# A change to a kernel

A Trainium2 kernel in raw Bass. Each change is traced through the code before it is run; then its result is given, and at the end why.

## The inputs

From the reference program:

~~~python
kernel_name = 'mk_metaformer_d2_conv_nchw256_r4_a414dd'
~~~

The reference program's inputs, by name, type and shape:

~~~text
x: float32 [8, 64, 16, 16]
L0_conv_w_off: float32 [27, 64, 3, 3]
L0_conv_b_off: float32 [27]
L0_conv_w: float32 [64, 64, 3, 3]
L0_conv_b: float32 [64]
L0_conv_gamma: float32 [64]
L0_conv_beta: float32 [64]
L0_conv_run_mean: float32 [64]
L0_conv_run_var: float32 [64]
L0_ffn_U_i: float32 [64, 64]
L0_ffn_V_i: float32 [64, 64]
L0_ffn_b_i: float32 [64]
L0_ffn_U_f: float32 [64, 64]
L0_ffn_V_f: float32 [64, 64]
L0_ffn_b_f: float32 [64]
L0_ffn_U_c: float32 [64, 64]
L0_ffn_V_c: float32 [64, 64]
L0_ffn_b_c: float32 [64]
L0_ffn_U_o: float32 [64, 64]
L0_ffn_V_o: float32 [64, 64]
L0_ffn_b_o: float32 [64]
L1_conv_offset_w: float32 [27, 64, 3, 3]
L1_conv_offset_b: float32 [27]
L1_conv_dcn_w: float32 [64, 64, 3, 3]
L1_ffn_router_w: float32 [8, 64]
L1_ffn_w1: float32 [8, 682, 64]
L1_ffn_w2: float32 [8, 64, 682]
L1_ffn_w3: float32 [8, 682, 64]
~~~

## The kernel

This version passes the check below. Parts that the changes do not touch are left out, as marked.

~~~python
from contextlib import ExitStack
import concourse.bass as bass
from concourse import mybir
F32 = mybir.dt.float32
F16 = mybir.dt.float16
I32 = mybir.dt.int32
ALU = mybir.AluOpType
ACT = mybir.ActivationFunctionType
AX = mybir.AxisListType
B, C, H, W = 8, 64, 16, 16
T = H * W
BQ = B // 2
COLS = BQ * T
P = 2 * C
TAPS = 9
OFF = 3 * TAPS
PW = W + 2
PADN = PW * PW
NP = 6
KG = 3
MATS = 2 * TAPS * 2
TG = 4
NG = MATS // TG
LAG = 4
NEXT = LAG - 1
TL = 5
RING = 3
SR = 6
SSCALE = 1024.0
ZTOP = 8
STEPS = H * W
CHUNK = 256
E = 8
HID = 682
FT = HID // 128
REST = HID % 128
PAIRS = E // 2
PT = 2 * FT + 1
PH = PT * 128
W2B = PT + 1
W13K = 2 * PAIRS * PH // CHUNK
W2K = PAIRS * W2B * C // CHUNK
PAIRK = 2 * PH // CHUNK + W2B * C // CHUNK
MAX0 = 4
POWER = MAX0 + W13K + W2K
SPLIT = (POWER + 16, POWER + 30 + 2 * PAIRK)
MLAG = 3
MR = 4
KTOP = 14
XSCALE = 256.0
ZSCALE = 2.0 ** (ZTOP - KTOP) / XSCALE
WTOP = 14
HSCALE = 2.0 ** 15 / (2 * C) ** 2
NCH = 4
CH = B * T // NCH
JJ = CH // 128
def build(nc, x, consts, conv_w, conv_b, sample_w, bn, lstm_u, lstm_v, lstm_b, router, w13, w2, out):
    with ExitStack() as ctx:
        def sb(name, shape, dt=F32):
            return ctx.enter_context(nc.sbuf_tensor(name, shape, dt))
        def sem(name):
            return ctx.enter_context(nc.semaphore(name))
        bank = [ctx.enter_context(nc.psum_tensor(f"bank{i}", [P, 512], F32)) for i in range(8)]
        tent_c = sb("tent_c", [P, 2, 2, TAPS, 16])
        ident = sb("ident", [P, P])
        mean_w = sb("mean_w", [P, P])
        rank_c = sb("rank_c", [P, E])
        xs = sb("xs", [P, COLS])
        xn = sb("xn", [P, COLS])
        xc = sb("xc", [P, COLS])
        sq = sb("sq", [P, COLS])
        pad = [sb(f"pad{p}", [P, PADN]) for p in range(2)]
        convw = [sb(f"convw{l}", [P, 2, NP, OFF]) for l in range(2)]
        convb = sb("convb", [OFF, 2])
        samw = [sb(f"samw{l}", [P, TAPS * C]) for l in range(2)]
        samp = [sb(f"samp{l}", [P, 2, TAPS * C], F16) for l in range(2)]
        flat = [sb(f"flat{p}", [P, T], F16) for p in range(2)]
        bnp = sb("bnp", [P, 6])
        bnw = sb("bnw", [P, 6])
        om = sb("om", [OFF, T])
        omt = [sb(f"omt{p}", [P, 2, OFF]) for p in range(2)]
        sig = [sb(f"sig{p}", [P, 2, TAPS]) for p in range(2)]
        dist = sb("dist", [P, 2, 2 * TAPS, 16])
        far = sb("far", [P, 2, 2 * TAPS, 16])
        tent = [sb(f"tent{p}", [P, 2, 2 * TAPS, 16]) for p in range(2)]
        tentx = [sb(f"tentx{p}", [P, 2, TAPS, 16]) for p in range(2)]
        st = [sb(f"st{p}", [P, 2, TAPS, 256]) for p in range(2)]
        spare = sb("spare", [P, 640])
        shi = sb("shi", [P, SR, TG, 128], F16)
        zw = [sb(f"zw{p}", [P, 2, TAPS, 2, C], F16) for p in range(2)]
        osb = sb("osb", [P, 2, 2, 2, C])
        cmax = sb("cmax", [P, 2])
        cpow = sb("cpow", [1, 3, 2])
        csc = sb("csc", [P, 2, 2])
        ores = sb("ores", [P, T])
        lu = sb("lu", [P, 2, 192])
        lv = sb("lv", [C, 192])
        lb = sb("lb", [1, 192])
        ones = sb("ones", [1, 128])
        hr = sb("hr", [C, 2 * W, B])
        scan_io = sb("scan_io", [C, 2, B, 4])
        cell = bank[7][0:C, 0:B * 4].rearrange("p (b k) -> p b k", k=4)
        tcell = sb("tcell", [C, B])
        tog = sb("tog", [C, B])
        hup = sb("hup", [P, 2, BQ, W])
        rw = sb("rw", [P, 2 * E])
        wmax = sb("wmax", [P, 2])
        wpart = sb("wpart", [P, W13K + W2K])
        wpow = sb("wpow", [1, 3, 2])
        wsc = sb("wsc", [P, 8])
        w13s = sb("w13s", [P, PAIRS, 2 * PH])
        wh = [sb(f"wh{q}", [P, 2 * PH], F16) for q in range(2)]
        wl = [sb(f"wl{q}", [P, 2 * PH], F16) for q in range(2)]
        w2f = sb("w2f", [P, PAIRS, W2B, C])
        w2p = [sb(f"w2p{q}", [P, W2B, 2, C], F16) for q in range(2)]
        hid = sb("hid", [P, MR, 512])
        def over(t, at, shape, dt=F32):
            n = 1
            for size in shape[1:]:
                n *= size
            flat = t.rearrange("p a b c -> p (a b c)")
            if dt == F16:
                return flat[:, at:at + n // 2].bitcast(F16)
            return flat[:, at:at + n]
        epsc = sb("epsc", [P, 3])
        dev = sb("dev", [P, 16])
        st0, st1 = st[0][:, :, :, :], st[1][:, :, :, :]
        xp = over(st0, 0, [P, 2 * COLS], F16)
        silu = over(st0, 1024, [P, 1024]).rearrange("p (u n) -> p u n", u=2)
        acc = over(st1, 0, [P, 2048]).rearrange("p (j h n) -> p j h n", j=8, h=2)
        slo = hid[:, 0:SR // 2, :].rearrange("p a b -> p (a b)").bitcast(F16) \
            .rearrange("p (s k n) -> p s k n", s=SR, k=TG)
        hh = zw[0][:, :, :, :, :].rearrange("p a b c d -> p (a b c d)")[:, 0:MR * 512] \
            .rearrange("p (u n) -> p u n", u=MR)
        hl = zw[1][:, :, :, :, :].rearrange("p a b c d -> p (a b c d)")[:, 0:MR * 512] \
            .rearrange("p (u n) -> p u n", u=MR)
        gt = xc[:, :].rearrange("p (k g e) -> p k g e", k=8, e=E)
        small = spare[:, 0:128].rearrange("p (k g) -> p k g", k=8)
        g1 = spare[:, 128:256].rearrange("p (j h e) -> p j h e", j=8, h=2)
        ge = spare[:, 256:320].rearrange("p (q j h k) -> p q j h k", q=2, j=8, h=2)
        def place(p, g):
            return (NG * p + g) % SR
        S = {}
        def s(name):
            if name not in S:
                S[name] = sem(name)
            return S[name]
        for l in range(2):
            for n in ("pads", "flat", "taps", "conv_done", "om_sb", "omt_ps", "omt_sb", "z_ps", "z_act",
                      "z_dve", "sig", "tent", "st_ready", "tr_done", "s_high", "s_low", "sz_done",
                      "dist", "far", "tents", "osb", "out_ps", "out_sb", "res"):
                s(f"c{l}_{n}")
        for l in range(4):
            for n in ("mean", "xc", "sq", "var", "sd", "rs", "rb", "rt", "xn"):
                s(f"n{l}_{n}")
        for n in ("ld_const", "ld_mean", "ld_x", "ld_conv", "ld_lstm", "ld_w13", "ld_late", "ld_w2",
                  "zero", "bn_a", "bn_d",
                  "c_max", "c_tr", "c_pow", "c_bc", "c_scale",
                  "w_part", "w_max", "w_tr", "w_pow", "w_bc", "w_scale", "w_fac", "w_high", "w_split", "w_stored", "l_scaled",
                  "l_gi", "l_o", "l_act", "l_oact", "l_c", "l_tc", "l_h", "l_hc", "l_up", "l_res", "l_init", "l_c0",
                  "m_w0", "m_w1", "m_high", "m_scaled", "m_parts", "m_log", "m_max", "m_exp", "m_sm", "m_ge",
                  "m_h", "m_silu", "m_hid", "m_hh", "m_hl", "m_zero", "m_y", "m_acc", "m_sum", "m_tr",
                  "m_out", "st_out"):
            s(n)
        def pixels(t, p0, p1, b4):
            return t[p0:p1, bass.ts(b4, T)]
        block = ctx.enter_context(nc.Block())
        @block.sync
        def _(sp):
            for hf in range(2):
                sp.dma_start(xs[hf * C:hf * C + C, :].rearrange("c (b t) -> c b t", b=BQ), x[hf])\
                    .then_inc(s("ld_x"), 16)
            sp.dma_start(convw[0][:, :, :, :], conv_w[0]).then_inc(s("ld_conv"), 16)
            sp.dma_start(convb[:, :], conv_b).then_inc(s("ld_conv"), 16)
            sp.dma_start(samw[0][:, :], sample_w[0]).then_inc(s("ld_conv"), 16)
            sp.dma_start(bnp[:, :], bn).then_inc(s("ld_conv"), 16)
            sp.dma_start(rank_c[:, :], consts[:, 2 * P:2 * P + E]).then_inc(s("ld_const"), 16)
            sp.dma_start(tent_c[:, :, :, :, :].rearrange("p a b c d -> p (a b c d)"),
                         consts[:, 2 * P + E:]).then_inc(s("ld_const"), 16)
            sp.dma_start(convw[1][:, :, :, :], conv_w[1]).then_inc(s("ld_conv"), 16)
            sp.dma_start(samw[1][:, :], sample_w[1]).then_inc(s("ld_late"), 16)
            sp.dma_start(lu[:, :, :], lstm_u).then_inc(s("ld_lstm"), 16)
            sp.dma_start(lv[:, :], lstm_v).then_inc(s("ld_lstm"), 16)
            sp.dma_start(lb[:, :], lstm_b).then_inc(s("ld_lstm"), 16)
            sp.dma_start(rw[:, :], router).then_inc(s("ld_late"), 16)
            for e in range(PAIRS):
                for hf in range(2):
                    sp.dma_start(w13s[hf * C:hf * C + C, e, :], w13[e]).then_inc(s("ld_w13"), 16)
            for e in range(PAIRS):
                sp.dma_start(w2f[:, e, :, :], w2[e]).then_inc(s("ld_w2"), 16)
            def parts(q):
                kept = w13s[:, 2 + q, :].bitcast(F16).rearrange("p (k n) -> p k n", k=2)
                kept2 = w2f[:, 2 + q, :, :].rearrange("p a c -> p (a c)").bitcast(F16)
                used2 = w2p[q][:, :, :, :].rearrange("p a k c -> p (a k c)")
                return ((kept[:, 0, :], wh[q][:, :]), (kept[:, 1, :], wl[q][:, :]), (kept2, used2))
            for q in range(2):
                sp.wait_ge(s("w_split"), q + 1)
                for kept, used in parts(q):
                    sp.dma_start(kept, used).then_inc(s("w_stored"), 16)
            for q in range(2):
                sp.wait_ge(s("w_stored"), 96)
                sp.wait_ge(s("m_h"), 2 * NCH * PT * (q + 1))
                sp.wait_ge(s("m_y"), NCH * (q + 1))
                for kept, used in parts(q):
                    sp.dma_start(used, kept).then_inc(s(f"m_w{q}"), 16)
            for q in range(2):
                sp.wait_ge(s("m_out"), q + 1)
                for hf in range(2):
                    sp.dma_start(out[hf][:, 2 * q:2 * q + 2, :],
                                 xs[hf * C:hf * C + C, q * 512:q * 512 + 512]
                                 .rearrange("c (b t) -> c b t", b=2)).then_inc(s("st_out"), 16)
            sp.wait_ge(s("st_out"), 64)
        @block.tensor
        def _(pe):
            def norm(l, ready, middle=None, end=None):
                for wait_sem, v in ready:
                    pe.wait_ge(s(wait_sem), v)
                for j in range(2):
                    nc.tensor.matmul(bank[j][:, :], mean_w[:, :], xs[:, j * 512:j * 512 + 512],
                                     start=True, stop=True).then_inc(s(f"n{l}_mean"), 1)
                for j in range(8):
                    if j % 4 == 0:
                        pe.wait_ge(s(f"n{l}_sq"), j // 4 + 1)
                    mm = nc.tensor.matmul(bank[2][:, 2 * j:2 * j + 2], sq[:, j * 128:j * 128 + 128],
                                          mean_w[:, 0:P:C], start=(j == 0), stop=True, skip_group_check=True)
                mm.then_inc(s(f"n{l}_var"), 1)
                if middle:
                    middle()
                pe.wait_ge(s(f"n{l}_rb"), 1)
                for j in range(8):
                    mm = nc.tensor.transpose(bank[j // 4][:, j % 4 * 128:j % 4 * 128 + 128],
                                             sq[:, j * 128:j * 128 + 128], ident[:, :])
                    if j % 4 == 3:
                        mm.then_inc(s(f"n{l}_rt"), 1)
                if end:
                    end()
            def conv(l):
                c = f"c{l}_"
                def offsets(m, half):
                    p = m % 2
                    if half == 0:
                        pe.wait_ge(s(c + "pads"), 2 * m + 2)
                        if m > 0:
                            pe.wait_ge(s(c + "omt_sb"), m)
                    img = pad[p][:, :].rearrange("p (y x) -> p y x", x=PW)
                    for j in range(half * NP // 2, (half + 1) * NP // 2):
                        ky, kx = j // 2, 2 * (j % 2)
                        mm = nc.tensor.matmul(bank[0][0:OFF, 0:T], convw[l][:, p, j, :],
                                              img[:, ky:ky + H, kx:kx + W], start=(j == 0), stop=(j == NP - 1))
                    if half == 1:
                        mm.then_inc(s(c + "conv_done"), 1)
                def turn_offsets(m):
                    pe.wait_ge(s(c + "om_sb"), m + 1)
                    for t in range(2):
                        mm = nc.tensor.transpose(bank[0][:, 256 + t * OFF:256 + (t + 1) * OFF],
                                                 om[:, t * 128:t * 128 + 128], ident[0:OFF, 0:OFF])
                    mm.then_inc(s(c + "omt_ps"), 1)
                def taps(m, half):
                    p = m % 2
                    pe.wait_ge(s(c + "flat"), 2 * m + 2)
                    if m + half > 0:
                        pe.wait_ge(s(c + "z_dve"), 4 * m + 2 * half)
                    src = flat[p][:, half * 128:half * 128 + 128]
                    for j, k0, k1 in ((0, 0, TL), (1, TL, TAPS)):
                        for part in range(2):
                            mm = nc.tensor.matmul(bank[1 + j][:, 0:(k1 - k0) * C], src,
                                                  samp[l][:, part, k0 * C:k1 * C],
                                                  start=(part == 0), stop=(part == 1))
                        mm.then_inc(s(c + "z_ps"), 1)
                def turn_weights(m, g):
                    last = TG * g + TG - 1
                    pe.wait_ge(s(c + "st_ready"), 6 * m + last // (2 * KG) + 1)
                    if NG * m + g >= RING:
                        pe.wait_ge(s(c + "s_low"), NG * m + g - RING + 1)
                    for k in range(TG):
                        t, tap, half = (TG * g + k) // 18, (TG * g + k) % 18 // 2, k % 2
                        mm = nc.tensor.transpose(bank[3 + g % RING][:, k * 128:k * 128 + 128],
                                                 st[m % 2][:, t, tap, half * 128:half * 128 + 128], ident[:, :])
                    mm.then_inc(s(c + "tr_done"), 1)
                def sums(m, h):
                    p = m % 2
                    pe.wait_ge(s(c + "s_low"), NG * m + h + 1)
                    if h == 0:
                        pe.wait_ge(s(c + "z_dve"), 4 * m + 4)
                        if m > 1 and p == 0:
                            pe.wait_ge(s(c + "osb"), m // 2)
                    for k in range(TG):
                        a = TG * h + k
                        t, tap, half = a // 18, a % 18 // 2, k % 2
                        lo = (2 * p + t) * 2 * C
                        for part in (shi, slo):
                            mm = nc.tensor.matmul(bank[6][:, lo:lo + 2 * C], part[:, place(p, h), k, :],
                                                  zw[p][:, half, tap, :, :].rearrange("p k c -> p (k c)"),
                                                  start=(p == 0 and a == 0 and part is shi), stop=(a % 18 == 17),
                                                  skip_group_check=True)
                    mm.then_inc(s(c + "sz_done"), 1)
                def turn(i):
                    pe.wait_ge(s(c + "osb"), i + 1)
                    if i > 0:
                        pe.wait_ge(s(c + "out_sb"), i)
                    for t in range(2):
                        for k in range(2):
                            mm = nc.tensor.matmul(bank[7][:, t * 128:t * 128 + 128],
                                                  osb[:, t, k, :, :].rearrange("p h c -> p (h c)"), ident[:, :],
                                                  start=(t == 0 and k == 0), stop=(k == 1), skip_group_check=True)
                    mm.then_inc(s(c + "out_ps"), 1)
# ... lines 307 to 337 left out
            def turn_max():
                pe.wait_ge(s("c_max"), 2)
                for k in range(2):
                    nc.tensor.transpose(bank[3][0:1, k * 128:k * 128 + 128], cmax[:, k:k + 1], ident[:, :])\
                        .then_inc(s("c_tr"), 1)
            def spread():
                pe.wait_ge(s("l_init"), 1)
                pe.wait_ge(s("c_pow"), 3)
                nc.tensor.matmul(bank[3][:, 256:258], ones[:, :], cpow[:, 2, :], start=True, stop=True)\
                    .then_inc(s("c_bc"), 1)
# ... lines 348 to 369 left out
            def largest_weights():
                pe.wait_ge(s("w_max"), 2)
                for k in range(2):
                    nc.tensor.transpose(bank[4][0:1, k * 128:k * 128 + 128], wmax[:, k:k + 1], ident[:, :])\
                        .then_inc(s("w_tr"), 1)
            def spread_scales():
                pe.wait_ge(s("w_pow"), 3)
                nc.tensor.matmul(bank[5][:, 0:2], ones[:, :], wpow[:, 2, :], start=True, stop=True)\
                    .then_inc(s("w_bc"), 1)
# ... lines 379 to 410 left out
            U = 2 * NCH * PT
            with pe.Fori(0, PAIRS // 2) as i:
                def first(u):
                    q, ch, k0 = u // (NCH * PT), u // PT % NCH, u % PT * 128
                    tok = slice(ch * CH, ch * CH + CH)
                    if u % (NCH * PT) == 0:
                        pe.wait_ge(s(f"m_w{q}"), 48 * i + 48)
                    pe.wait_ge(s("m_hid"), U * i + u + 1)
                    for k in range(2):
                        col = k * PH + k0
                        bk = bank[2 * k + u % 2]
                        nc.tensor.matmul(bk[:, :], wh[q][:, col:col + 128], xp[:, tok], start=True, stop=False)
                        nc.tensor.matmul(bk[:, :], wl[q][:, col:col + 128], xp[:, tok], start=False, stop=True)\
                            .then_inc(s("m_h"), 1)
# ... lines 425 to 453 left out
        def _(act):
            act.dma_start(mean_w[:, :], consts[:, 0:P]).then_inc(s("ld_mean"), 16)
            act.dma_start(ident[:, :], consts[:, P:2 * P]).then_inc(s("ld_mean"), 16)
            def norm(l, eps):
                for j in range(2):
                    col = slice(j * 512, j * 512 + 512)
                    act.wait_ge(s(f"n{l}_xc"), j + 1)
                    nc.scalar.activation(sq[:, col], xc[:, col], ACT.Square).then_inc(s(f"n{l}_sq"), 1)
                act.wait_ge(s(f"n{l}_var"), 1)
                nc.scalar.activation(dev[:, :], bank[2][:, 0:16], ACT.Sqrt, bias=epsc[:, eps:eps + 1])\
                    .then_inc(s(f"n{l}_sd"), 1)
            def conv(l):
                c = f"c{l}_"
                def pads(m):
                    p, b4 = m % 2, m // 2
                    own, other = C * p, C * (1 - p)
                    if m > 1:
                        act.wait_ge(s(c + "conv_done"), m - 1)
                    src = pixels(xn, own, own + C, b4).rearrange("c (y x) -> c y x", x=W)
                    for lo, x0 in ((own, 1), (other, 0)):
                        dst = pad[p][lo:lo + C, :].rearrange("c (y x) -> c y x", x=PW)
                        nc.scalar.copy(dst[:, 1:1 + H, x0:x0 + W], src).then_inc(s(c + "pads"), 1)
                def offsets(m):
                    act.wait_ge(s(c + "conv_done"), m + 1)
                    nc.scalar.activation(om[:, :], bank[0][0:OFF, 0:T], ACT.Identity,
                                         bias=convb[:, l:l + 1]).then_inc(s(c + "om_sb"), 1)
                def turned(m):
                    p = m % 2
                    if m > 1:
                        act.wait_ge(s(c + "tent"), m - 1)
                    act.wait_ge(s(c + "omt_ps"), m + 1)
                    nc.scalar.copy(omt[p][:, :, :].rearrange("p t k -> p (t k)"), bank[0][:, 256:256 + 2 * OFF])\
                        .then_inc(s(c + "omt_sb"), 1)
                    act.wait_ge(s(c + "omt_sb"), m + 1)
                    nc.scalar.activation(sig[p][:, :, :], omt[p][:, :, 2 * TAPS:OFF], ACT.Sigmoid)\
                        .then_inc(s(c + "sig"), 1)
                def tents(m):
                    act.wait_ge(s(c + "dist"), m + 1)
                    nc.scalar.activation(far[:, :, :, :], dist[:, :, :, :], ACT.Abs).then_inc(s(c + "far"), 1)
                    act.wait_ge(s(c + "far"), m + 1)
                    if m > 1:
                        act.wait_ge(s(c + "st_ready"), 6 * (m - 1))
                    nc.scalar.activation(tent[m % 2][:, :, :, :], far[:, :, :, :], ACT.Relu, scale=-1.0,
                                         bias=epsc[:, 2:3]).then_inc(s(c + "tents"), 1)
                def taps(m, half):
                    for j, k0, k1 in ((0, 0, TL), (1, TL, TAPS)):
                        act.wait_ge(s(c + "z_ps"), 4 * m + 2 * half + j + 1)
                        nc.scalar.activation(zw[m % 2][:, half, k0:k1, 0, :],
                                             bank[1 + j][:, 0:(k1 - k0) * C].rearrange("p (k c) -> p k c", c=C),
                                             ACT.Copy, scale=ZSCALE).then_inc(s(c + "z_act"), 1)
                def high(m, g):
                    act.wait_ge(s(c + "tr_done"), NG * m + g + 1)
                    if NG * m + g >= SR:
                        act.wait_ge(s(c + "sz_done"), NG * m + g - SR + 1)
                    nc.scalar.activation(shi[:, place(m % 2, g), :, :].rearrange("p k n -> p (k n)"),
                                         bank[3 + g % RING][:, :], ACT.Copy, scale=SSCALE)\
                        .then_inc(s(c + "s_high"), 1)
                def summed(i):
                    act.wait_ge(s(c + "sz_done"), NG * (2 * i + 2))
                    if i > 0:
                        act.wait_ge(s(c + "out_ps"), i)
                    for p in range(2):
                        ins = nc.scalar.copy(osb[:, :, :, p, :],
                                             bank[6][:, p * 256:p * 256 + 256]
                                             .rearrange("p (t k c) -> p t k c", t=2, k=2))
                    ins.then_inc(s(c + "osb"), 1)
                def result(i):
                    act.wait_ge(s(c + "out_ps"), i + 1)
                    if i > 0:
                        act.wait_ge(s(c + "res"), i)
                    if l == 0:
                        nc.scalar.activation(ores[:, :], bank[7][:, 0:T], ACT.Relu, scale=bnw[:, 0:1],
                                             bias=bnw[:, 4:5]).then_inc(s(c + "out_sb"), 1)
                    else:
                        nc.scalar.activation(ores[:, :], bank[7][:, 0:T], ACT.Copy, scale=csc[:, 1, 1:2])\
                            .then_inc(s(c + "out_sb"), 1)
# ... lines 530 to 588 left out
            def lift(r, hf):
                if r >= 2:
                    act.wait_ge(s("l_res"), r - 1)
                nc.scalar.activation(hup[C * hf:C * hf + C, r % 2, :, :],
                                     hr[:, r % 2 * W:r % 2 * W + W, BQ * hf:BQ * hf + BQ].rearrange("p t b -> p b t"),
                                     ACT.Copy, scale=0.5).then_inc(s("l_up"), 1)
            act.wait_ge(s("l_init"), 4)
            for n in range(STEPS):
# ... lines 597 to 603 left out
                act.wait_ge(s("l_c"), n + 1)
                nc.scalar.activation(tcell[:, :], cell[:, :, 3], ACT.Tanh, scale=0.5).then_inc(s("l_tc"), 1)
                if r > 0 and 1 <= t <= 2:
                    lift(r - 1, t - 1)
# ... lines 608 to 624 left out
            U = 2 * NCH * PT
            with act.Fori(0, PAIRS // 2) as i:
                def high(u):
                    act.wait_ge(s("m_hid"), U * i + u + 3)
                    nc.scalar.copy(hh[:, u % MR, :], hid[:, u % MR, :]).then_inc(s("m_hh"), 1)
# ... lines 630 to 637 left out
        def _(gp):
# ... lines 639 to 658 left out
                def add(i):
                    gp.wait_ge(s(c + "out_sb"), i + 1)
                    nc.gpsimd.tensor_tensor(pixels(xs, 0, P, i), pixels(xs, 0, P, i), ores[:, :], ALU.add)\
                        .then_inc(s(c + "res"), 1)
# ... lines 663 to 686 left out
            U = 2 * NCH * PT
# ... lines 688 to 693 left out
        def _(dve):
# ... lines 695 to 716 left out
                def flats(m):
                    p, b4 = m % 2, m // 2
                    own, other = C * p, C * (1 - p)
                    if m > 1:
                        dve.wait_ge(s(c + "z_ps"), 4 * (m - 1))
                    whole = pixels(xn, own, own + C, b4)
                    nc.vector.tensor_scalar(flat[p][own:own + C, :], whole, XSCALE, None, ALU.mult)\
                        .then_inc(s(c + "flat"), 1)
                    dve.wait_ge(s(c + "flat"), 2 * m + 1)
                    nc.vector.scalar_tensor_tensor(out=flat[p][other:other + C, :], in0=whole, scalar=XSCALE,
                                                   in1=flat[p][own:own + C, :], op0=ALU.mult, op1=ALU.subtract)\
                        .then_inc(s(c + "flat"), 1)
                def tap_images(m, half):
                    for j, k0, k1 in ((0, 0, TL), (1, TL, TAPS)):
                        dve.wait_ge(s(c + "z_act"), 4 * m + 2 * half + j + 1)
                        nc.vector.scalar_tensor_tensor(
                            out=zw[m % 2][:, half, k0:k1, 1, :],
                            in0=bank[1 + j][:, 0:(k1 - k0) * C].rearrange("p (k c) -> p k c", c=C),
                            scalar=ZSCALE, in1=zw[m % 2][:, half, k0:k1, 0, :],
                            op0=ALU.mult, op1=ALU.subtract).then_inc(s(c + "z_dve"), 1)
                def distances(m):
                    dve.wait_ge(s(c + "omt_sb"), m + 1)
                    if m > 0:
                        dve.wait_ge(s(c + "far"), m)
                    shift = omt[m % 2][:, :, 0:2 * TAPS].unsqueeze(3).broadcast_to([P, 2, 2 * TAPS, 16])
                    nc.vector.tensor_tensor(dist[:, :, :, :], tent_c[:, :, :, :, :].rearrange("p t a k n -> p t (a k) n"),
                                            shift, ALU.add).then_inc(s(c + "dist"), 1)
                def weighted(m):
                    p = m % 2
                    dve.wait_ge(s(c + "tents"), m + 1)
                    dve.wait_ge(s(c + "sig"), m + 1)
                    nc.vector.tensor_tensor(tentx[p][:, :, :, :], tent[p][:, :, TAPS:2 * TAPS, :],
                                            sig[p][:, :, :].unsqueeze(3).broadcast_to([P, 2, TAPS, 16]), ALU.mult)\
                        .then_inc(s(c + "tent"), 1)
                def low(m, g):
                    dve.wait_ge(s(c + "s_high"), NG * m + g + 1)
                    nc.vector.scalar_tensor_tensor(out=slo[:, place(m % 2, g), :, :].rearrange("p k n -> p (k n)"),
                                                   in0=bank[3 + g % RING][:, :], scalar=SSCALE,
                                                   in1=shi[:, place(m % 2, g), :, :].rearrange("p k n -> p (k n)"),
                                                   op0=ALU.mult, op1=ALU.subtract).then_inc(s(c + "s_low"), 1)
# ... lines 757 to 779 left out
            def largest():
                dve.wait_ge(s("ld_conv"), 80)
                dve.wait_ge(s("ld_late"), 32)
                for l in range(2):
                    nc.vector.tensor_reduce(cmax[:, l:l + 1], samw[l][:, :], AX.X,
                                            ALU.max, apply_absolute_value=True).then_inc(s("c_max"), 1)
            def power(name, pw, src, top):
                dve.wait_ge(s(f"{name}_tr"), 2)
                nc.vector.reduce_max(pw[:, 0, :], src[0:1, 0:256].rearrange("p (k n) -> p k n", k=2), AX.X)\
                    .then_inc(s(f"{name}_pow"), 1)
                dve.wait_ge(s(f"{name}_pow"), 1)
                nc.vector.tensor_scalar(pw[:, 1, :], pw[:, 0, :], 2.0 ** -100, 2.0 ** -top, ALU.max, ALU.mult)\
                    .then_inc(s(f"{name}_pow"), 1)
                dve.wait_ge(s(f"{name}_pow"), 2)
                nc.vector.tensor_scalar(pw[:, 2, :].bitcast(I32), pw[:, 1, :].bitcast(I32), 0x7F800000, None,
                                        ALU.bitwise_and).then_inc(s(f"{name}_pow"), 1)
# ... lines 796 to 801 left out
            def split_taps(l):
                dve.wait_ge(s("c_scale"), 2)
                nc.vector.tensor_scalar(samp[l][:, 0, :], samw[l][:, :], csc[:, l, 0:1], None, ALU.mult)\
                    .then_inc(s(f"c{l}_taps"), 1)
                dve.wait_ge(s(f"c{l}_taps"), 1)
                nc.vector.scalar_tensor_tensor(out=samp[l][:, 1, :], in0=samw[l][:, :], scalar=csc[:, l, 0:1],
                                               in1=samp[l][:, 0, :], op0=ALU.mult, op1=ALU.subtract)\
                    .then_inc(s(f"c{l}_taps"), 1)
# ... lines 810 to 829 left out
            def largest_part(k):
                if k == 0:
                    dve.wait_ge(s("ld_w13"), 16 * 2 * PAIRS)
                    dve.wait_ge(s("ld_w2"), 16 * PAIRS)
                if k < W13K:
                    part = w13s[:, :, :].rearrange("p e n -> p (e n)")[:, k * CHUNK:k * CHUNK + CHUNK]
                else:
                    part = w2f[:, :, :, :].rearrange("p e a c -> p (e a c)")
                    part = part[:, (k - W13K) * CHUNK:(k - W13K) * CHUNK + CHUNK]
                nc.vector.tensor_reduce(wpart[:, k:k + 1], part, AX.X, ALU.max, apply_absolute_value=True)\
                    .then_inc(s("w_part"), 1)
# ... lines 841 to 885 left out
            def residual(r):
                dve.wait_ge(s("l_up"), 2 * (r + 1))
                row = slice(r * W, r * W + W)
                nc.vector.tensor_tensor(xsv[:, :, row], xsv[:, :, row], hup[:, r % 2, :, :], ALU.add)\
                    .then_inc(s("l_res"), 1)
            dve.wait_ge(s("l_init"), 4)
            dve.wait_ge(s("l_c0"), 1)
            for n in range(STEPS):
# ... lines 894 to 902 left out
                dve.wait_ge(s("l_tc"), n + 1)
                nc.vector.scalar_tensor_tensor(out=hr[:, n % (2 * W), :], in0=tog[:, :], scalar=1.0, in1=tcell[:, :],
                                               op0=ALU.add, op1=ALU.mult).then_inc(s("l_h"), 1)
                if n < STEPS - 1:
# ... lines 907 to 925 left out
            def col(k):
                return gt[:, k, :, :]
            def wide(a):
                return a.unsqueeze(2).broadcast_to([P, 16, E])
            red = [small[:, k, :] for k in range(8)]
            sm = [0]
            def note(ins):
                sm[0] += 1
                ins.then_inc(s("m_sm"), 1)
                dve.wait_ge(s("m_sm"), sm[0])
# ... lines 936 to 967 left out
            U = 2 * NCH * PT
# ... lines 969 to 1007 left out
def kernel(**inputs):
# ... lines 1009 to 1021 left out
    rank = np.tile(E - np.arange(E), (P, 1))
    consts = np.concatenate([mean, np.eye(P), rank, tents], 1).astype(f)
    def halves(t, fill):
        return np.stack([np.concatenate([t, fill], 0), np.concatenate([fill, t], 0)], 1)
    def conv_weights(w, order):
        w = w[order]
        main = np.stack([w[:, :, ky, kx] for ky in range(3) for kx in (0, 2)], 0)
        zero = np.zeros_like(w[:, :, 0, 0])
        side = np.stack([t for ky in range(3) for t in (w[:, :, ky, 1], zero)], 0)
        return halves(main.transpose(2, 0, 1), side.transpose(2, 0, 1))
    def sample_weights(w):
        t = w.transpose(1, 2, 3, 0).reshape(C, TAPS * C)
        return np.concatenate([t, t], 0)
# ... lines 1035 to 1067 left out
    dram = {k: nc.dram_tensor(k, v.shape, F32, kind="ExternalInput").ap() for k, v in arrays.items()}
    out = nc.dram_tensor("out", (B, C, H, W), F32, kind="ExternalOutput").ap()
# ... lines 1070 to 1074 left out
~~~

## The check

Each version is built for the chip and then run in the instruction-level simulator with its race detector on. The run must end, and the outputs must be finite and agree with the reference within bounds. A version can fail by a data race, a semaphore race, a deadlock, NaN or inf, wrong values, a read of memory that it has not written, or a refusal by the build. The simulator fills memory that was never written with NaN and refuses most reads of bytes that still belong to an earlier tile.

## Change 1, to the kernel above

~~~diff
--- before.py
+++ after.py
@@ -100,7 +100,7 @@
         hr = sb("hr", [C, 2 * W, B])
         scan_io = sb("scan_io", [C, 2, B, 4])
         cell = bank[7][0:C, 0:B * 4].rearrange("p (b k) -> p b k", k=4)
-        tcell = sb("tcell", [C, B])
+        tcell = bank[5][0:C, 256:256 + B]
         tog = sb("tog", [C, B])
         hup = sb("hup", [P, 2, BQ, W])
         rw = sb("rw", [P, 2 * E])
~~~

### Trace

1. There is one hunk. `tcell = sb("tcell", [C, B])` becomes `tcell = bank[5][0:C, 256:256 + B]`. The scratch moves from SBUF to PSUM bank 5, partitions 0 to 63, fp32 columns 256 to 263 (bytes 1024 to 1055 of the 2 KiB bank). No semaphore or loop changes.

2. Uses of the name. ACT writes it: `act.wait_ge(s("l_c"), n + 1)`, then `nc.scalar.activation(tcell[:, :], cell[:, :, 3], ACT.Tanh, scale=0.5).then_inc(s("l_tc"), 1)`. DVE reads it: `dve.wait_ge(s("l_tc"), n + 1)`, then `in0=tog[:, :], ... in1=tcell[:, :]`. `tcell[:, :]` on the slice still gives [64, 8], so the shapes match `tog` and the slot of `hr`.

3. Is each operand legal? ACT may read bank 7 and write bank 5, with a 4-byte dtype. The DVE instruction has one PSUM tensor, `tcell`, since `tog` is SBUF; the Trainium skill's PSUM page permits at most one PSUM tensor input. The byte start 1024 is aligned. GpSimd and DMA are not seen to touch `tcell`. Legality closes, and SBUF shrinks by 32 bytes per partition.

4. Are the bytes written before they are read? At n=0, ACT waits for l_c 1 and writes; DVE waits for l_tc 1 and reads. At n=100 both values are 101, and at n=255 both are 256. The read follows the write every time. Can tanh n+1 overwrite bytes DVE still reads? Tanh n+1 waits for l_c n+2, which should come from DVE's update for the next step, behind the `l_h` instruction on that in-order queue; the exact line is left out. No fault shows there.

5. Who else uses bank 5? In the convolutions it is a transpose target: `bank[3 + g % RING]`, with RING=3, gives banks 3, 4 and 5; ACT `high` and DVE `low` read it. The scan starts with `act.wait_ge(s("l_init"), 4)`; the increments are left out, but the scan consumes the result of the first convolution, and the second comes after the scan. In the expert part, `first` uses `bank[2 * k + u % 2]`, banks 0 to 3, and comes after the scan. Neither is the evident problem.

6. The remaining printed user is `spread_scales`: `pe.wait_ge(s("w_pow"), 3)`, then a matmul into `bank[5][:, 0:2]`, all 128 partitions, `start=True`. When does it run? `largest_part(k)` is cut into W13K + W2K pieces. With PH = 11*128 = 1408, W13K = 8*1408/256 = 44 and W2K = 4*12*64/256 = 12. `MAX0 = 4` gives POWER = 60, and SPLIT begins at 76, against STEPS = 256. These constants read as step numbers of the scan, so the weight scales are made roughly between steps 60 and 76 while tanh runs each step. The call itself is left out.

7. Are the bytes disjoint, and is that enough? Columns 0 to 1 and 256 to 263 do not overlap, and the matmul's `start=True` clears written-bits only, not data, so the `tcell` values survive. The PSUM page, however, sets the hazard by bank and 32-partition quadrant, not by address: a TensorE write and a ScalarE write, or a VectorE read, in one bank and quadrant collide even at disjoint columns. Quadrants 0 and 1 are shared here.

8. Does any wait order the matmul against tanh? `spread_scales` waits only for w_pow 3, from DVE's `power`. Tanh waits only for l_c. Suppose w_pow reaches 3 near step 60, behind that step's `l_h`. PE can then have gates for step 61 out already, and ACT and DVE can go on to l_c 62 and tanh 61 while the matmul runs. Neither `l_tc` nor `l_h` appears in `spread_scales`, and `w_bc` does not appear before the tanh. An order could come only from a hidden placement, such as DVE waiting for w_bc before its next cell update, or the matmul preceding the next gate matmuls on PE.

9. The consumer of `bank[5][:, 0:2]` lies in `scales`, left out. If it is on DVE between cell updates, DVE order plus l_c may keep it from tanh; that would not order tanh and the PE matmul in the intervening steps.

10. Could the change hang or give wrong numbers first? Every wait count is as before, so no cycle is added. Values stay the same unless a collision alters them.

11. Weighing: operands, initial write and reuse are sound. The riskiest access is tanh's write to bank 5 around steps 60 to 76, beside the `spread_scales` write, with no printed wait between them. The forecast is a PSUM bank conflict, tempered by the hidden placement of the call.

Verdict before the run: it fails with a data race (chance of passing: 36 in 100).

### Result

The version failed with a data race.

~~~text
PsumBankConflict: PSUM bank conflict (core 0): Activation WRITE(bank5) and the earlier PE WRITE(bank5) both use PSUM bank 5, partitions 0-31, and nothing orders them: the earlier instruction is PE instruction #1299 and engine Activation is only synchronized with PE instructions through #1298.
Prior Instruction I-1779 :  PE Matmult wait:S[w_pow]>=3 out=[dt.float32@bank5_set:[[512, 128], [1, 2]]] in=[dt.float32@wpow_set+4:[[6, 1], [1, 2]], dt.float32@ones_set:[[128, 1], [1, 128]]] start_tensor_calc=True stop_tensor_calc=True tile_size=(32, 128) tile_position=(0, 0)  update:S[w_bc]++1
Current Instruction I-6297 : ACT Activation wait:S[l_c]>=68 out=[dt.float32@bank5_set+256:[[512, 64], [1, 8]]] in=[dt.float32@bank7_set+3:[[512, 64], [4, 8]], 0, 0.5, 0] func=ActivationFunctionType.Tanh  update:S[l_tc]++1
~~~

## Trying a fix

Steps 7 and 8 found it: PE #1299 (I-1779, w_pow 3, columns 0 to 1) and Activation's tanh (I-6297, l_c 68, n=67, column 256) share bank 5; Activation knows PE only through #1298. `tcell` needs a bank ordered throughout the scan: `cell`'s bank 7.

~~~diff
--- before.py
+++ after.py
@@ -101,5 +101,5 @@
         scan_io = sb("scan_io", [C, 2, B, 4])
         cell = bank[7][0:C, 0:B * 4].rearrange("p (b k) -> p b k", k=4)
-        tcell = bank[5][0:C, 256:256 + B]
+        tcell = bank[7][0:C, B * 4:B * 5]
         tog = sb("tog", [C, B])
         hup = sb("hup", [P, 2, BQ, W])
~~~

Columns 32 to 39 lie behind `cell`'s 0 to 31. Tanh already reads bank 7 after `l_c`; the DVE read follows `l_tc`, and the next tanh follows that read through `l_c`. The new risk is Activation touching `cell` again before `l_h`, or a later bank 7 user released before the last read. Both rest on left-out lines, but the recurrence through `hr` likely orders them, so a pass is expected. Chance of passing: 85 in 100.

The patched version passed the check.

The pass confirms that bank 7, columns 32 to 39, is free of reported conflicts; it does not show which left-out waits order its accesses, and the patched version was not run on a chip. The patch cures the fault: `tcell` stays in PSUM, apart from the `spread_scales` matmul, with no added wait. That bank 7 is "ordered throughout the scan", and that the recurrence through `hr` orders it, rested on left-out lines.

## Why change 1 failed

The PSUM page gives the rule: two engines must be ordered when they touch the same bank and 32-partition quadrant, at whatever columns. In the starting kernel `tcell` was in SBUF, which kept tanh's write and the DVE read of it out of every PSUM bank.

The results on a chip can be harmed: the PSUM page measures a TensorE write with a ScalarE write at disjoint columns of one bank and quadrant raising `PSUM_COLLISION`, on one host. It happens only if the two really overlap in time; not run for this kernel.

The trace in hindsight. The forecast was right. Steps 7 and 8 decided it: the hazard goes by bank and quadrant, and `spread_scales` "waits only for w_pow 3". Step 6's arithmetic holds: 44 + 12 + 4 = 60, SPLIT starts at 76, and the reported n = 67 lies between.

Step 8's "`w_bc` does not appear before the tanh" goes beyond the printed lines, since lines before the tanh are left out; the message bears out that no wait there covers the matmul. Steps 6, 8 and 9 rested on the hidden call placement, and step 4 on the hidden `l_c` update. The result settles the placement doubt for the reported pair. Step 4's reuse question is answered by the starting kernel and the patched version: with the same waits on `tcell`, in SBUF and in bank 7, neither reports a race. No second fault showed.

To carry over. When scratch moves from SBUF into a PSUM bank, list every other engine's access to that bank and quadrant during its lifetime, one-off side work included, and find a wait, or a chain of waits and queue order, that orders each pair, since disjoint columns do not separate them.
